# A change to a kernel

A Trainium2 kernel in raw Bass. Each change is traced through the code before it is run; then its result is given, and at the end why.

## The inputs

From the reference program:

~~~python
kernel_name = 'mk_adaln_d2_jaxref_r8_9cff30'
~~~

The reference program's inputs, by name, type and shape:

~~~text
L0_attn_x: float32 [2, 1024, 128]
L0_attn_norm_w: float32 [2, 128]
L0_attn_Win: float32 [2, 512, 128]
L0_attn_conv_w: float32 [2, 256, 4]
L0_attn_conv_b: float32 [2, 256]
L0_attn_Wx: float32 [2, 96, 256]
L0_attn_Wdt: float32 [2, 256, 64]
L0_attn_bdt: float32 [2, 256]
L0_attn_A_log: float32 [2, 256, 16]
L0_attn_Dp: float32 [2, 256]
L0_attn_Wout: float32 [2, 128, 256]
L0_ffn_Wq: float32 [128, 1024]
L0_ffn_bq: float32 [1024]
L0_ffn_Wk: float32 [128, 1024]
L0_ffn_bk: float32 [1024]
L0_ffn_Wv: float32 [128, 1024]
L0_ffn_bv: float32 [1024]
L0_ffn_Wr: float32 [128, 16]
L0_ffn_br: float32 [16]
L0_ffn_Wo: float32 [256, 128]
L0_ffn_bo: float32 [128]
L0_c: float32 [2, 128]
L0_wmod: float32 [128, 768]
L1_attn_Wqkv: float32 [384, 128]
L1_attn_bqkv: float32 [384]
L1_attn_Wr: float32 [257, 8]
L1_attn_br: float32 [257]
L1_ffn_router_w: float32 [128, 8]
L1_ffn_router_b: float32 [8]
L1_ffn_w1: float32 [8, 128, 1024]
L1_ffn_b1: float32 [8, 1024]
L1_ffn_w2: float32 [8, 512, 128]
L1_ffn_b2: float32 [8, 128]
L1_c: float32 [2, 128]
L1_wmod: float32 [128, 768]
~~~

## The kernel

This version passes the check below. Parts that the changes do not touch are left out, as marked.

~~~python
from contextlib import ExitStack
import concourse.bass as bass
from concourse import mybir
F32 = mybir.dt.float32
BF16 = mybir.dt.bfloat16
U32 = mybir.dt.uint32
ALU = mybir.AluOpType
ACT = mybir.ActivationFunctionType
AX = mybir.AxisListType
P = 128
NB = 2
SEQ = 1024
TOK = NB * SEQ
D = 128
CH = 512
NCH = TOK // CH
EPS = 1e-5
NL = 2
ED = 256
NH2 = ED // P
NS = 16
RK = 64
NCONV = 4
class Core:
    def __init__(self, nc, whole):
        self.nc = nc
        self.whole = whole
        self.sems = []
    def sb(self, stack, name, shape, dt=F32):
        return stack.enter_context(self.nc.sbuf_tensor(name, shape, dt))
    def sem(self, name):
        handle = self.nc.alloc_semaphore(name=name)
        self.sems.append(handle)
        return handle
    def reuse_semaphores(self):
        self.nc.clear_and_free_semaphores(self.sems)
        self.nc.all_engine_barrier()
        self.sems = []
def chunk(c):
    return slice(c * CH, (c + 1) * CH)
# ... lines 41 to 52 left out
        def _(sp):
            for l in range(2):
                sp.dma_start(cT[:, l, :], A[f"c{l}"]).then_inc(c_loaded, 16)
                sp.dma_start(wmod[:, l, :], A[f"wmod{l}"]).then_inc(wmod_loaded, 16)
            sp.dma_start(T["xT"][:, :], A["xT"]).then_inc(x_loaded, 16)
            sp.wait_ge(x_loaded, 16)
        @block.gpsimd
        def _(pool):
            pool.memset(T["mean_w"][:, :], 1.0 / D).then_inc(const_ready, 1)
            pool.memset(T["ones_bf"][:, :], 1.0).then_inc(const_ready, 1)
            pool.memset(T["ones"][:, :], 1.0).then_inc(const_ready, 1)
            pool.memset(T["eps"][:, :], EPS).then_inc(const_ready, 1)
            pool.memset(T["ident"][:, :], 0.0).then_inc(const_ready, 1)
            pool.wait_ge(const_ready, 5)
            pool.affine_select(out=T["ident"][:, :], in_=T["ident"][:, :], compare_op=ALU.not_equal, fill=1.0,
                               base=0, pattern=[[-1, P]], channel_multiplier=1).then_inc(const_ready, 1)
            pool.wait_ge(const_ready, 6)
            pool.tensor_copy(T["ident_bf"][:, :], T["ident"][:, :]).then_inc(const_ready, 1)
        @block.scalar
        def _(act):
            act.wait_ge(c_loaded, 32)
            act.activation(silu_c[:, :, :], cT[:, :, :], ACT.Silu).then_inc(silu_ready, 1)
        @block.tensor
        def _(pe):
            pe.wait_ge(silu_ready, 1)
            pe.wait_ge(wmod_loaded, 32)
            for l in range(2):
                for j in range(6):
                    at = (l * 6 + j) * NB
                    mm = pe.matmul(T["ps"][:, 0, at:at + NB], wmod[:, l, j * D:(j + 1) * D], silu_c[:, l, :],
                                   start=True, stop=True)
            mm.then_inc(mod_summed, 1)
# ... lines 85 to 88 left out
            dve.tensor_copy(mod[:, :, :, :].rearrange("p l j b -> p (l j b)"), T["ps"][:, 0, 0:2 * 6 * NB])\
# ... lines 90 to 102 left out
def spread_column(pe, T, column, c):
    for j in range(CH // P):
        t = c * (CH // P) + j
        mm = pe.matmul(T["ps"][:, c, j * P:(j + 1) * P], column[:, t:t + 1].broadcast_to([P, P]), T["ident"][:, :],
                       start=True, stop=True)
    return mm
def column_means(pe, T, sq, c, bank):
    for j in range(CH // P):
        t = c * (CH // P) + j
        mm = pe.matmul(T["ps"][:, bank, t:t + 1], sq[:, t * P:(t + 1) * P], T["mean_w"][:, 0:1], start=True, stop=True)
    return mm
def layernorm(nc, core, T, name, layer, part, dst, residual=None):
    x, ps, mod = T["xT"], T["ps"], T["mod"]
    NT = TOK // P
    with ExitStack() as st:
# ... lines 118 to 126 left out
        def _(pe):
            for c in range(NCH):
                if residual is not None:
                    pe.wait_ge(x_added, c + 1)
                pe.matmul(ps[:, c, :], T["mean_w"][:, :], x[:, chunk(c)], start=True, stop=True).then_inc(mean_ready, 1)
            for c in range(NCH):
                pe.wait_ge(squared, c + 1)
                mm = column_means(pe, T, sq, c, 4)
            mm.then_inc(var_ready, 1)
            pe.wait_ge(rstd_ready, 1)
            for c in range(NCH):
                spread_column(pe, T, rstd, c).then_inc(spread, 1)
        @block.scalar
        def _(act):
            for c in range(NCH):
                act.wait_ge(centred, c + 1)
                act.activation(sq[:, chunk(c)], cen[:, chunk(c)], ACT.Square).then_inc(squared, 1)
            act.wait_ge(var_ready, 1)
            act.activation(rstd[:, :], ps[:, 4, 0:NT], ACT.Sqrt, bias=T["eps"][:, 0:1]).then_inc(std_ready, 1)
            for c in range(NCH):
                b = c * CH // SEQ
                act.wait_ge(normed, c + 1)
                act.activation(dst[:, chunk(c)], cen[:, chunk(c)], ACT.Identity, bias=mod[:, layer, part, b:b + 1])\
                   .then_inc(done, 1)
        @block.vector
        def _(dve):
            if residual is not None:
                src, l, j = residual
                for c in range(NCH):
# ... lines 156 to 170 left out
def log1p_factors(degree=8):
    import numpy as np
    f = lambda e: np.log1p(e) / e
    poly = np.polynomial.chebyshev.Chebyshev.interpolate(f, degree, domain=[0, 1])\
        .convert(kind=np.polynomial.Polynomial, domain=[-1, 1], window=[-1, 1])
    s = poly.coef[-1] ** (1 / degree)
    roots = [z for z in poly.roots() if z.imag > 0]
    assert len(roots) == degree // 2
    return float(s), [(float(-s * z.real), float((s * z.imag) ** 2)) for z in roots]
def mamba_layer(nc, core, T, A, L, bc_dram):
    h, ps = T["hT"], T["ps"]
    n = f"m{L}_"
    with ExitStack() as st:
        def sb(name, shape, dt=F32):
            return core.sb(st, n + name, shape, dt)
        def sem(name):
            return core.sem(n + name)
        win = sb("win", [P, 2 * ED])
        wx = sb("wx", [P, NH2, RK + 2 * NS])
# ... lines 190 to 193 left out
        TAP, CB, BDT, DP, AL = 0, NCONV, NCONV + 1, NCONV + 2, NCONV + 3
# ... lines 195 to 202 left out
        PADW = NCONV - 1 + SEQ
# ... lines 204 to 213 left out
        BCR = slice(RK, RK + 2 * NS)
# ... lines 215 to 221 left out
        MORE_AT = 2
# ... lines 223 to 241 left out
        B_, C_ = 0, 1
        def steps(eng, b, body, first=0):
            last = b == NB - 1
            with eng.Fori(first // 2, NS // 2 - 2 * last) as i:
                for s in range(2):
                    body(b * NS + 2 * i + s, 2 * i + s, s, lambda k: True)
            if last:
                for n in range(NS - 4, NS):
                    body(b * NS + n, n, n % 2, lambda k: n + k < NS)
# ... lines 251 to 272 left out
        def _(pool):
# ... lines 274 to 283 left out
            for b in range(NB):
                own = dbc[BCR, b * SEQ:(b + 1) * SEQ]
                pool.wait_ge(dt_copied, 2 * b + 2)
                for k in range(3):
                    p = parts[BCR, k, b * SEQ:(b + 1) * SEQ]
                    if k or b:
                        pool.wait_ge(split_step, 5 * b + 2 * k)
                    pool.tensor_copy(p, own).then_inc(split_step, 1)
# ... lines 292 to 311 left out
        def _(pe):
# ... lines 313 to 320 left out
            for c in range(NCH):
                pe.wait_ge(normed, c + 1)
                for m in range(4):
                    if c == 0 and m == 0:
                        pe.wait_ge(normed, NCH)
                    if c >= 2:
# ... lines 327 to 349 left out
            def spread(v, s, turn, before):
                pe.wait_ge(rows_ready[v][s], 16 * turn)
                if not isinstance(before, int) or before:
                    pe.wait_ge(row_copied[v], before)
                for c in range(2):
                    mm = pe.matmul(ps[:, 4 + 2 * v + c, :], T["ones_bf"][0:3, :],
                                   rows[:, v, s, c * CH:(c + 1) * CH], start=True, stop=True)
                mm.then_inc(row_spread[v], 1)
            def start_sums(b):
                for m in range(NH2):
                    for c in range(2):
                        mm = pe.matmul(ps[:, 2 * m + c, :], diag_d[:, m, :], xs[:, m, chunk(2 * b + c)],
                                       start=True, stop=False, skip_group_check=True)
                mm.then_inc(y_init, 1)
# ... lines 364 to 371 left out
            for b in range(NB):
                def step(g, n, s, live):
                    turn = lambda k: (g - s) // 2 + (s + k) // 2 + 1
                    for m in range(NH2):
                        pe.wait_ge(multiplied, 2 * g + 5 + m)
                        for c in range(2):
                            mm = pe.matmul(ps[:, 2 * m + c, :], T["ident"][:, :], prod[:, s, m, c * CH:(c + 1) * CH],
                                           start=False, stop=False, skip_group_check=True)
                        if m == 0 and live(3):
                            spread(B_, 1 - s, turn(3), g + 3)
                    mm.then_inc(y_summed, 1)
                    if live(2):
                        spread(C_, s, turn(2), g + 2)
# ... lines 385 to 395 left out
        def _(act):
# ... lines 397 to 419 left out
            def exponential(u):
                q = slice(u * SEQ, (u + 1) * SEQ)
                bank = (4 + 2 * u) % 8
                act.wait_ge(dl_ready, u + 1)
                act.wait_ge(vmax, u + 1)
                act.activation(flat[:, q].rearrange("p (a t) -> p a t", a=2), ps[:, bank:bank + 2, :], ACT.Abs,
                               bias=chan[:, u % NH2, BDT:BDT + 1]).then_inc(ab_ready, 1)
                act.wait_ge(ab_ready, u + 1)
                act.activation(flat[:, q], flat[:, q], ACT.Exp, scale=-1.0).then_inc(ex_ready, 1)
# ... lines 429 to 440 left out
            def copy_row(v, s, spread, used, uses):
                act.wait_ge(row_spread[v], spread)
                act.wait_ge(used, uses)
                act.activation(bc[:, v, s, :].rearrange("p (c t) -> p c t", t=CH), ps[:, 4 + 2 * v:6 + 2 * v, :],
                               ACT.Copy).then_inc(row_copied[v], 1)
            copy_row(B_, 0, 3, drive_ready, 1)
            for b in range(NB):
                def step(g, n, s, live):
                    for m in range(NH2):
                        act.wait_ge(scanned, 2 * g + 1 + m)
                        act.activation(decay[:, s, m, :], delta[:, m, b * SEQ:(b + 1) * SEQ], ACT.Exp,
                                       scale=rate[:, m, bass.ds(n, 1)]).then_inc(decay_ready, 1)
                    if live(1):
                        copy_row(B_, 1 - s, g + 4, drive_ready, g + 2)
                    copy_row(C_, s, g + 3, multiplied, 2 * g + 2)
                steps(act, b, step)
        @block.vector
        def _(dve):
# ... lines 459 to 471 left out
            def convolve(b, m):
                n = (NCONV - 1) * (b * NH2 + m)
                t = xs[:, m, b * SEQ:(b + 1) * SEQ]
                dve.wait_ge(xc_late if b else xc_copied, 4)
                dve.tensor_scalar(t, pad[:, m, b, 0:SEQ], chan[:, m, TAP:TAP + 1], None, ALU.mult)\
                   .then_inc(conv_step, 1)
# ... lines 478 to 485 left out
            def copy_dbc(c):
                dve.wait_ge(dbc_ready, c + 1)
                dve.tensor_copy(dbc[:, chunk(c)], ps[0:RK + 2 * NS, c, :]).then_inc(dt_copied, 1)
            def positive(u):
                b, m = divmod(u, NH2)
                bank = (4 + 2 * u) % 8
                dve.wait_ge(dl_ready, u + 1)
                dve.tensor_scalar(du[:, m, b * SEQ:(b + 1) * SEQ].rearrange("p (a t) -> p a t", a=2),
                                  ps[:, bank:bank + 2, :], chan[:, m, BDT:BDT + 1], 0.0, ALU.add, ALU.max)\
                   .then_inc(vmax, 1)
            convolve(0, 0)
# ... lines 497 to 507 left out
            for k, u, i in factor_order:
# ... lines 509 to 517 left out
                dve.scalar_tensor_tensor(out=flat2[:, q], in0=hs[:, u % 2, :], scalar=factors[i][1],
                                         in1=flat2[:, q] if i else flat[:, q], op0=ALU.add, op1=ALU.mult)\
                   .then_inc(log_step, 1)
                if i == len(factors) - 1 and u % 2:
                    for v in (u - 1, u):
                        dve.wait_ge(log_step, k + v - u + 1)
# ... lines 524 to 535 left out
            def add_output(b):
                for c in range(2):
                    dve.wait_ge(out_ready, 2 * b + c + 1)
                    tt = chunk(2 * b + c)
                    dve.tensor_tensor(h[:, tt], h[:, tt], ps[:, c, :], ALU.add).then_inc(added, 1)
            def step(g, n, s, live):
                dve.wait_ge(drive_ready, g + 3)
                for m in range(NH2):
                    dve.wait_ge(decay_ready, 2 * g + 1 + m)
                    dve.wait_ge(multiplied, 2 * g + 3 + m)
                    dve.tensor_tensor_scan(hs[:, m, :], decay[:, s, m, :], drive[:, s, m, :], 0.0,
                                           ALU.mult, ALU.add).then_inc(scanned, 1)
                dve.wait_ge(row_copied[C_], g + 1)
                dve.wait_ge(y_summed, g + 1)
                for m in range(NH2):
                    dve.wait_ge(scanned, 2 * g + 5 + m)
                    dve.tensor_tensor(prod[:, s, m, :], hs[:, m, :], bc[:, C_, s, :], ALU.mult).then_inc(multiplied, 1)
            for b in range(NB):
                if b:
                    step(b * NS, 0, 0, None)
                    add_output(b - 1)
                    step(b * NS + 1, 1, 1, None)
                steps(dve, b, step, first=2 if b else 0)
                dve.wait_ge(y_init, b + 1)
                dve.wait_ge(y_summed, 2 + (b + 1) * NS)
# ... lines 561 to 564 left out
N_HEAD, N_ACT, DH = 16, 4, 64
NT_B = SEQ // P
def route_heads(nc, core, T, A):
    h, ps = T["hT"], T["ps"]
    with ExitStack() as st:
        def sb(name, shape, dt=F32):
            return core.sb(st, "r_" + name, shape, dt)
        wr, br, bo = sb("wr", [P, N_HEAD]), sb("br", [NB, N_HEAD]), sb("bo", [P, 1])
        hsum, logit, nmax = sb("hsum", [P, NB]), sb("logit", [NB, N_HEAD]), sb("nmax", [NB, 1])
# ... lines 574 to 579 left out
        def _(sp):
            sp.dma_start(wr[:, :], A["wr"]).then_inc(loaded, 16)
            for b in range(NB):
                sp.dma_start(br[b:b + 1, :], A["br"]).then_inc(loaded, 16)
            sp.dma_start(bo[:, :], A["bo"]).then_inc(loaded, 16)
            sp.wait_ge(step, 9)
            for b in range(NB):
                sp.dma_start(T["head_index"][0:1, b * N_ACT:(b + 1) * N_ACT], idx[b:b + 1, 0:N_ACT]).then_inc(moved, 16)
            sp.wait_ge(moved, 32)
        @block.tensor
        def _(pe):
            pe.wait_ge(loaded, 64)
            pe.wait_ge(step, 2)
            pe.matmul(ps[0:NB, 0, 0:N_HEAD], hsum[:, :], wr[:, :], start=True, stop=True).then_inc(pe_step, 1)
            pe.wait_ge(step, 14)
            for b in range(NB):
                mm = pe.matmul(ps[:, 1, b * N_ACT:(b + 1) * N_ACT], T["ident"][0:NB, b:b + 1].broadcast_to([NB, P]),
                               gates[:, :], start=True, stop=True)
            mm.then_inc(pe_step, 1)
        @block.scalar
        def _(act):
            act.wait_ge(step, 5)
            act.activation(dist[:, :], logit[:, :], ACT.Exp, bias=nmax[:, :], accum_out=total[:, 0:1]).then_inc(act_step, 1)
            act.wait_ge(step, 10)
            act.activation(ev[:, :], val[:, 0:N_ACT], ACT.Exp, bias=nmax[:, :], accum_out=total[:, 1:2]).then_inc(act_step, 1)
            act.activation(ez[:, :], nmax[:, :], ACT.Exp).then_inc(act_step, 1)
# ... lines 606 to 636 left out
def chosen_heads(nc, core, T, A):
    x, h, ps = T["xT"], T["hT"], T["ps"]
    with ExitStack() as st:
        def sb(name, shape, dt=F32):
            return core.sb(st, "a_" + name, shape, dt)
        def sem(name):
            return core.sem("a_" + name)
        PAIRS, TP = N_ACT // 2, 2 * NT_B
        half = [slice(0, DH), slice(DH, 2 * DH)]
# ... lines 646 to 659 left out
        q_ready, k_ready, v_ready, bo_added = sem("q"), sem("k"), sem("v"), sem("bo_added")
        scored, maxed, expd, turned = sem("scored"), sem("maxed"), sem("expd"), sem("turned")
        t_copied = [sem("t_dve"), sem("t_act")]
        weighed, inverted, normed = sem("weighed"), sem("inverted"), sem("normed")
# ... lines 664 to 686 left out
        def _(pool):
            pool.memset(v[:, :, :, DH:DH + 1], 1.0).then_inc(ones_set, 1)
# ... lines 689 to 711 left out
                    def scores(n):
                        own, t = half[n // NT_B], n % NT_B
                        pe.wait_ge(expd, TP * g + n + 1)
                        for c in range(2):
                            mm = pe.matmul(ps[:, 2 * (n % 2) + c, :], qT[own, t * P:(t + 1) * P], kT[own, c * CH:(c + 1) * CH],
                                           start=True, stop=True)
                        mm.then_inc(scored, 1)
# ... lines 719 to 751 left out
        def _(act):
# ... lines 753 to 755 left out
            for b in range(NB):
                with act.Fori(0, PAIRS) as i:
# ... lines 758 to 761 left out
                    def exps(n):
                        act.wait_ge(maxed, TP * g + n + 1)
                        act.wait_ge(turned, 2 * TP * g + 2 * n + 2)
                        act.activation(two(prob[:, n % 2, :]), ps[:, 2 * (n % 2):2 * (n % 2) + 2, :], ACT.Exp,
                                       bias=nmax[:, n % 2:n % 2 + 1]).then_inc(expd, 1)
# ... lines 767 to 776 left out
        def _(dve):
# ... lines 778 to 782 left out
            for b in range(NB):
                xb = x[:, b * SEQ:(b + 1) * SEQ]
                dve.tensor_scalar(xb, xb, T["gate_bo"][:, b:b + 1], None, ALU.add).then_inc(bo_added, 1)
                with dve.Fori(0, PAIRS) as i:
# ... lines 787 to 808 left out
                    def maxima(n):
                        dve.wait_ge(scored, TP * g + n + 1)
                        dve.wait_ge(expd, TP * g + n + 1)
                        dve.tensor_reduce(nmax[:, n % 2:n % 2 + 1], ps[:, 2 * (n % 2):2 * (n % 2) + 2, :], AX.XY, ALU.max,
                                          negate=True).then_inc(maxed, 1)
                    def normalise(n):
                        dve.wait_ge(weighed, TP * g + n + 3)
                        dve.reciprocal(rsum[:, n % 2:n % 2 + 1], ps[:, 6 + n % 2, DH:DH + 1]).then_inc(inverted, 1)
                        dve.wait_ge(inverted, TP * g + n + 1)
                        dve.tensor_scalar(o[:, n % NT_B, n // NT_B, :], ps[:, 6 + n % 2, 0:DH], rsum[:, n % 2:n % 2 + 1], None,
                                          ALU.mult).then_inc(normed, 1)
# ... lines 820 to 841 left out
NG = NB * H1
WIN = 128
NREL = 2 * WIN + 1
NP3 = 3
STACK = NP3 * NP3 * HD
BIAS_ROWS = slice(STACK, STACK + NP3)
MAX_ROWS = slice(STACK + NP3, STACK + 2 * NP3)
KPOS, KALL = STACK + NP3, STACK + 2 * NP3
Q_, KL_, KR_ = range(3)
LEFT, RIGHT, ONES = range(3)
LOWEST = -3.0e38
def relative_parts(nc, core, T, A, dram, v, wstack):
    h, ps = T["hT"], T["ps"]
    with ExitStack() as st:
        def sb(name, shape, dt=F32):
            return core.sb(st, "p_" + name, shape, dt)
        def sem(name):
            return core.sem("p_" + name)
        w, cols = sb("w", [P, 3, D]), sb("cols", [P, 4])
        bv, table, brow = sb("bv", [1, D]), sb("table", [HD + 1, NREL]), sb("brow", [1, 2])
# ... lines 862 to 887 left out
        def _(pool):
            pool.memset(consts[:, ONES, :, :], 1.0).then_inc(ones_set, 1)
            pool.wait_ge(tstep, 11)
            pool.dma_start(dram["table"].rearrange("k r n -> r k n"), tpart[:, :, :]).then_inc(wst, 16)
            for a in (Q_, KL_):
                pool.wait_ge(p1, a + 1)
                pool.tensor_tensor(full[:, a, :], full[:, a, :], part[:, a, 0, :], ALU.subtract).then_inc(r1, 1)
# ... lines 895 to 917 left out
        def _(act):
# ... lines 919 to 924 left out
            for a in range(3):
                act.wait_ge(*((r1, a + 1) if a < KR_ else (r1_late, 1)))
                act.activation(part[:, a, 1, :], full[:, a, :], ACT.Copy).then_inc(p2, 1)
            for a in range(3):
# ... lines 929 to 931 left out
        def _(dve):
# ... lines 933 to 945 left out
            dve.wait_ge(q_ready, 1)
            dve.tensor_scalar(banks(full[:, Q_, :]), ps[:, 0:4, :], cols[:, 0:1], None, ALU.add).then_inc(full_ready, 1)
            dve.wait_ge(k_ready, 1)
            dve.tensor_scalar(banks(scaled[:, :]), ps[:, 4:8, :], cols[:, 1:2], HD ** -0.5, ALU.add, ALU.mult)\
# ... lines 950 to 963 left out
def relative_attention(nc, core, T, A, dram, v, wstack, oacc):
    ps = T["ps"]
    with ExitStack() as st:
        def sb(name, shape, dt=F32):
            return core.sb(st, "l_" + name, shape, dt)
        def sem(name):
            return core.sem("l_" + name)
        TURN_AT = 5
        NSL = 4
        stack = [sb(n, [KALL, NSL, SEQ], BF16) for n in ("qs", "kl", "kr")]
        qb = sb("qb", [KPOS, 2, SEQ], BF16)
        rel = sb("rel", [P, 2, NT_B, NREL])
        band = sb("band", [P, NSL, NT_B, 3 * P])
        probT = sb("probT", [P, 2, SEQ])
        seen = sb("seen", [P, 3, NT_B])
        nmax, nparts, nrow = sb("nmax", [P, NT_B]), sb("nparts", [P, NP3 * NT_B], BF16), sb("nrow", [NP3 * NT_B, P], BF16)
        junk, inv = sb("junk", [P, 3 * P]), sb("inv", [P, NT_B])
        VAT, VW = 32, 64
        vhead = sb("vhead", [P, 2, NT_B, VAT + VW])
        outT = sb("outT", [P, CH])
        inside = sb("inside", [P, P])
        inside_set = sem("inside")
        rows_set, qb_rows_set, lowest_set = sem("rows_set"), sem("qb_rows_set"), sem("lowest")
        stack_loaded = [sem(f"stack{s}") for s in range(NSL)]
        qb_loaded, band_loaded = [sem(f"qb{s}") for s in range(2)], [sem(f"band{s}") for s in range(2)]
        rel_ready, rel_copied, rel_stored, band_step, band_ready = (sem(x) for x in ("rel", "relc", "rels", "bstep", "bready"))
        s1_ready, maxed, dstep = sem("s1"), sem("maxed"), sem("dstep")
        n_turned, n_copied, n_loaded = sem("n_turned"), sem("n_copied"), sem("n_loaded")
        s2_ready, expd, weighed = sem("s2"), sem("expd"), sem("weighed")
        inverted, normed = sem("inverted"), sem("normed")
        v_placed, out_copied, o_turned = sem("v_placed"), sem("out_copied"), sem("o_turned")
        block = st.enter_context(nc.Block())
        def rel_bank(g, k):
            return 2 + k % 4 if isinstance(g, int) and g < 2 else 7
        def stages(eng, body):
            with eng.Fori(0, NG // 4 - 1) as i:
                for q in range(4):
                    body(4 * i + q, q, lambda k: True, lambda k, n: n * i + k // (4 // n))
            for q in range(4):
                g = NG - 4 + q
                body(g, q, lambda k: g + k < NG, lambda k, n: n * (NG // 4 - 1) + k // (4 // n))
        @block.sync
        def _(sp):
            def at(g):
                return g * HD if isinstance(g, int) else sp.snap(g * HD)
            def rows(a, first, k):
                own = slice(k, k + 1) if a == Q_ else slice(0, NP3)
                return dram["rows"][a][own, bass.ds(first, HD), :].broadcast_to([NP3, HD, SEQ])
            def load_rows(dst, s, a, first, sem):
                for k in range(NP3):
                    sp.dma_start(dst[k * NP3 * HD:(k + 1) * NP3 * HD, s, :], rows(a, first, k)).then_inc(sem, 16)
            def load_qb(first, s):
                load_rows(qb, s, Q_, first, qb_loaded[s])
            def load_stack(first, s):
                for a in range(3):
                    load_rows(stack[a], s, a, first, stack_loaded[s])
            def store_rel(g, s2, reads_before):
                sp.wait_ge(rel_copied, NT_B * g + NT_B + 1)
                if reads_before is not None:
                    sp.wait_ge(band_loaded[s2], reads_before)
                sp.dma_start(dram["rel"][s2].rearrange("t (p r) -> p t r", p=P), rel[:, s2, :, :]).then_inc(rel_stored, 16)
            def load_band(g, s2, s4):
                sp.wait_ge(rel_stored, 16 * g + 16)
                flat = dram["rel"][s2]
                sp.dma_start(band[:, s4, :, 0:2 * P], flat[:, 0:P * 2 * P].rearrange("t (p c) -> p t c", p=P))\
                  .then_inc(band_loaded[s2], 16)
                sp.dma_start(band[:, s4, :, 2 * P:3 * P], flat[:, P:P + P * 2 * P].rearrange("t (p c) -> p t c", p=P)[:, :, P:2 * P])\
                  .then_inc(band_loaded[s2], 16)
            def load_max(g, s4):
                sp.wait_ge(n_copied, g + 1)
                sp.dma_start(stack[Q_][MAX_ROWS, s4, :], nrow[:, :]).then_inc(n_loaded, 16)
            sp.dma_start(qb[BIAS_ROWS, :, :], dram["const"][ONES].unsqueeze(1).broadcast_to([NP3, 2, SEQ])).then_inc(qb_rows_set, 16)
            load_qb(at(0), 0)
            load_qb(at(1), 1)
            store_rel(0, 0, None)
            for a in range(3):
                const = dram["const"][(ONES, LEFT, RIGHT)[a]]
                sp.dma_start(stack[a][BIAS_ROWS, :, :], const.unsqueeze(1).broadcast_to([NP3, NSL, SEQ])).then_inc(rows_set, 16)
                if a != Q_:
                    sp.dma_start(stack[a][MAX_ROWS, :, :], dram["const"][ONES].unsqueeze(1).broadcast_to([NP3, NSL, SEQ]))\
                      .then_inc(rows_set, 16)
            load_band(0, 0, 0)
# ... lines 1046 to 1069 left out
        def _(pool):
# ... lines 1071 to 1084 left out
            def place_v(g, s2):
                if not isinstance(g, int) or g:
                    pool.wait_ge(weighed, NT_B * g - NT_B + 2)
                pool.tensor_copy(vhead[:, s2, :, VAT:VAT + HD].unsqueeze(2), v[:, :, bass.ds(g, 1), :]).then_inc(v_placed, 1)
            def trim(g, s2, s4, reads):
                last, first = band[:, s4, :, 2 * P:3 * P], band[:, s4, :, 0:P]
                pool.wait_ge(band_loaded[s2], reads)
                pool.tensor_tensor(last, last, rel[:, s2, :, NREL - 1:NREL].broadcast_to([P, NT_B, P]), ALU.subtract)\
                    .then_inc(band_step, 1)
                pool.affine_select(out=first, in_=first, compare_op=ALU.is_ge, fill=0.0, base=0,
                                   pattern=[[0, NT_B], [1, P]], channel_multiplier=-1).then_inc(band_step, 1)
                pool.wait_ge(band_step, 2 * g + 1)
                pool.tensor_tensor(last, last, inside[:, :].unsqueeze(1).broadcast_to([P, NT_B, P]), ALU.mult)\
                    .then_inc(band_ready, 1)
            place_v(0, 0)
            for g in range(2):
                trim(g, g, g, 32)
            def body(g, q, live, per):
                if live(1):
                    place_v(g + 1, (q + 1) % 2)
                if live(2):
                    trim(g + 2, q % 2, (q + 2) % NSL, 32 * per(q + 2, 2) + 32)
            stages(pool, body)
        @block.tensor
        def _(pe):
            ident = T["ident"]
            def relative(g, k, s2, loads):
                if k == 0:
                    pe.wait_ge(qb_loaded[s2], loads)
                if k == TURN_AT and not (isinstance(g, int) and g < 3):
                    pe.wait_ge(n_copied, g - 1)
                n = NT_B * g + k
                if not isinstance(g, int) or g >= 2:
                    pe.wait_ge(rel_copied, n + 1)
                elif n >= 4:
                    pe.wait_ge(rel_copied, n - 2)
                pe.matmul(ps[:, rel_bank(g, k), 0:NREL], qb[0:KPOS, s2, k * P:(k + 1) * P], wstack[0:KPOS, :], start=True, stop=True)\
                  .then_inc(rel_ready, 1)
            def first_scores(g, t, s4, loads):
                if t == 0:
                    pe.wait_ge(stack_loaded[s4], loads)
                pe.wait_ge(maxed, NT_B * g + t + 1)
                edge = (t + 1) * P
                for c in range(2):
                    lo, hi = c * CH, (c + 1) * CH
                    cut = min(max(edge, lo), hi)
                    first = True
                    for a, x0, x1 in ((KL_, lo, cut), (KR_, cut, hi)):
                        if x1 > x0:
                            mm = pe.matmul(ps[:, c, x0 - lo:x1 - lo], stack[Q_][0:KPOS, s4, t * P:(t + 1) * P],
                                           stack[a][0:KPOS, s4, x0:x1], start=first, stop=False, skip_group_check=True)
                            first = False
                mm.then_inc(s1_ready, 1)
            def turn_max(g, relatives):
                pe.wait_ge(dstep, 6 * g + 6)
                pe.wait_ge(rel_copied, relatives + 1)
                pe.transpose(ps[0:NP3 * NT_B, 7, 0:P // 2].bitcast(BF16), nparts[:, :], T["ident_bf"][:, :])\
                  .then_inc(n_turned, 1)
            def second_scores(g, t, s4):
                if t == 0:
                    pe.wait_ge(n_loaded, 16 * g + 16)
                pe.wait_ge(expd, NT_B * g + t + 1)
                bank = 2 + 2 * (t % 2)
                for c in range(2):
                    lo, hi = c * CH, (c + 1) * CH
                    cut = min(max(t * P, lo), hi)
                    first = True
                    for a, x0, x1 in ((KR_, lo, cut), (KL_, cut, hi)):
                        if x1 > x0:
                            pe.matmul(ps[:, bank + c, x0 - lo:x1 - lo], stack[a][0:KALL, s4, t * P:(t + 1) * P],
                                      stack[Q_][0:KALL, s4, x0:x1], start=first, stop=False, skip_group_check=True)
                            first = False
                for i in range(max(t - 1, 0), min(t + 2, NT_B)):
                    blk = t - i + 1
                    mm = pe.matmul(ps[:, bank + i // 4, (i % 4) * P:(i % 4 + 1) * P], band[:, s4, i, blk * P:(blk + 1) * P],
                                   ident[:, :], start=False, stop=False, skip_group_check=True)
                mm.then_inc(s2_ready, 1)
            def weigh(g, t, s2):
                pe.wait_ge(expd, NT_B * g + t + 3)
                if t == 0:
                    pe.wait_ge(v_placed, g + 1)
                    pe.wait_ge(normed, g + 1)
                for c in range(2):
                    at = VAT - c * VAT
                    mm = pe.matmul(ps[0:VW, 6, :], vhead[:, s2, t, at:at + VW], probT[:, t % 2, c * CH:(c + 1) * CH],
                                   start=(t == 0 and c == 0), stop=False, skip_group_check=True)
                mm.then_inc(weighed, 1)
            def turn_out(g):
                pe.wait_ge(out_copied, g + 1)
                for j in range(CH // P):
                    mm = pe.transpose(ps[:, 6, j * P:(j + 1) * P], outT[:, j * P:(j + 1) * P], ident[:, :])
                mm.then_inc(o_turned, 1)
            pe.sem_inc(weighed, 2)
            pe.sem_inc(s2_ready, 4 * NT_B)
            pe.wait_ge(qb_rows_set, 16)
            for g in range(2):
                for k in range(NT_B):
                    relative(g, k, g, 16 * NP3)
            pe.wait_ge(rows_set, 80)
            for t in range(NT_B):
                first_scores(0, t, 0, 9 * 16)
                for k in range(2 * t - NT_B, 2 * t - NT_B + 2):
                    if k >= 0:
                        relative(2, k, 0, 2 * 16 * NP3)
            turn_max(0, 3 * NT_B)
            pe.wait_ge(n_copied, 1)
            second_scores(0, 0, 0)
            FIRST_AT = {0: (0, 1), 1: (None, 2), 2: (3, 4), 3: (None, 5), 4: (6, 7)}
            def body(g, q, live, per):
                s4n = (q + 1) % NSL
                def next_relative(k):
                    if live(3):
                        relative(g + 3, k, (q + 3) % 2, 16 * NP3 * (per(q + 3, 2) + 1))
                for t in range(NT_B):
                    if t < NT_B - 1:
                        second_scores(g, t + 1, q)
                    if t == TURN_AT + 1:
                        next_relative(TURN_AT)
                    early, late = FIRST_AT.get(t, (None, None)) if live(1) else (None, None)
                    if early is not None:
                        next_relative(t)
                        first_scores(g + 1, early, s4n, 9 * 16 * (per(q + 1, 1) + 1))
                    weigh(g, t, q % 2)
                    if late is not None:
                        first_scores(g + 1, late, s4n, 9 * 16 * (per(q + 1, 1) + 1))
                    if t != TURN_AT:
                        if early is None:
                            next_relative(t)
                    elif live(1):
                        turn_max(g + 1, NT_B * (g + 3) + TURN_AT if live(3) else NT_B * NG)
                if live(1):
                    second_scores(g + 1, 0, s4n)
# ... lines 1217 to 1219 left out
        def _(act):
            act.sem_inc(rel_copied, 1)
            act.sem_inc(expd, 2)
            def copy_rel(g, k, s2):
                act.wait_ge(rel_ready, NT_B * g + k + 1)
                if k == 0:
                    act.wait_ge(band_ready, g + 1)
                act.activation(rel[:, s2, k, :], ps[:, rel_bank(g, k), 0:NREL], ACT.Copy).then_inc(rel_copied, 1)
            def copy_max(g):
                act.wait_ge(n_turned, g + 1)
                if not (isinstance(g, int) and g == 0):
                    act.wait_ge(n_loaded, 16 * g)
                act.activation(nrow[:, :], ps[0:NP3 * NT_B, 7, 0:P // 2].bitcast(BF16), ACT.Copy).then_inc(n_copied, 1)
# ... lines 1233 to 1238 left out
            def exponentials(g, t):
                act.wait_ge(s2_ready, NT_B * (g + 4) + t + 1)
                act.wait_ge(weighed, NT_B * g + t + 1)
                bank = 2 + 2 * (t % 2)
                act.activation(probT[:, t % 2, :].rearrange("p (c t) -> p c t", t=CH), ps[:, bank:bank + 2, :], ACT.Exp)\
                   .then_inc(expd, 1)
            exponentials(0, 0)
            def body(g, q, live, per):
                for t in range(NT_B):
                    if t < NT_B - 1:
                        exponentials(g, t + 1)
                    if live(1) and t == TURN_AT:
                        copy_max(g + 1)
                    if live(3) and t != TURN_AT:
                        for k in ((TURN_AT, t) if t == TURN_AT + 1 else (t,)):
                            copy_rel(g + 3, k, (q + 3) % 2)
                act.wait_ge(weighed, NT_B * g + NT_B + 2)
                act.activation(outT[0:VW, :], ps[0:VW, 6, :], ACT.Copy).then_inc(out_copied, 1)
                if live(1):
                    exponentials(g + 1, 0)
            stages(act, body)
        @block.vector
        def _(dve):
            dve.wait_ge(lowest_set, 2)
            dve.sem_inc(maxed, 1)
            dve.sem_inc(normed, 1)
            def maxima(g, t, s4):
                if t == 0:
                    dve.wait_ge(band_ready, g + 3)
                dve.wait_ge(s1_ready, NT_B * g + t + 1)
                s1 = ps[:, 0:2, :].rearrange("p c t -> p (c t)")
                lo, hi = max(t - 1, 0) * P, min(t + 2, NT_B) * P
                if lo:
                    dve.tensor_reduce(seen[:, 1, t:t + 1], s1[:, 0:lo], AX.X, ALU.max)
                if hi < SEQ:
                    dve.tensor_reduce(seen[:, 2, t:t + 1], s1[:, hi:SEQ], AX.X, ALU.max)
                off = lo - (t - 1) * P
                dve.tensor_tensor_reduce(junk[:, 0:hi - lo], s1[:, lo:hi], band[:, s4, t, off:off + hi - lo], 1.0, LOWEST,
                                         ALU.add, ALU.max, seen[:, 0, t:t + 1]).then_inc(maxed, 1)
            def split_max(g):
                n = 6 * g
                dve.wait_ge(maxed, NT_B * g + NT_B + 1)
                if not (isinstance(g, int) and g == 0):
                    dve.wait_ge(n_turned, g)
                dve.tensor_reduce(nmax[:, :], seen[:, :, :].rearrange("p k t -> p t k"), AX.X, ALU.max, negate=True)\
                   .then_inc(dstep, 1)
                for k in range(NP3):
                    p = nparts[:, k * NT_B:(k + 1) * NT_B]
                    dve.wait_ge(dstep, n + 2 * k + 1)
                    dve.tensor_copy(p, nmax[:, :]).then_inc(dstep, 1)
                    if k < NP3 - 1:
                        dve.wait_ge(dstep, n + 2 * k + 2)
                        dve.tensor_tensor(nmax[:, :], nmax[:, :], p, ALU.subtract).then_inc(dstep, 1)
            def normalise(g):
                sums = ps[:, 6, :].rearrange("p (j c x) -> p c j x", j=CH // P, x=VAT)[:, 0:2, :, :]
                dve.wait_ge(o_turned, g + 1)
                dve.reciprocal(inv[:, :].rearrange("p (c j) -> p c j", c=2).unsqueeze(3), sums[:, :, :, HD:HD + 1]).then_inc(inverted, 1)
                dve.wait_ge(inverted, g + 1)
                for c in range(2):
                    half = slice(c * (CH // P), (c + 1) * (CH // P))
                    ins = dve.tensor_tensor(oacc[:, half, bass.ds(g, 1), :].rearrange("p t o d -> p t (o d)"),
                                            sums[:, c, :, 0:HD], inv[:, half].unsqueeze(2).broadcast_to([P, CH // P, HD]), ALU.mult)
                ins.then_inc(normed, 1)
            for t in range(NT_B):
                maxima(0, t, 0)
            split_max(0)
            def body(g, q, live, per):
                if live(1):
                    for t in range(NT_B):
                        maxima(g + 1, t, (q + 1) % NSL)
                    split_max(g + 1)
                normalise(g)
            stages(dve, body)
def add_heads(nc, core, T, oacc):
    x, ps = T["xT"], T["ps"]
# ... lines 1314 to 1317 left out
        def _(pe):
            for c in range(NCH):
                b, o = divmod(c, 2)
                for j in range(4):
                    mm = pe.transpose(ps[:, c, j * P:(j + 1) * P],
                                      oacc[:, 4 * o + j, b * H1:(b + 1) * H1, :].rearrange("p g d -> p (g d)"), T["ident"][:, :])
                mm.then_inc(turned, 1)
        @block.vector
        def _(dve):
            for c in range(NCH):
                b = c * CH // SEQ
                dve.wait_ge(turned, c + 1)
                dve.scalar_tensor_tensor(out=x[:, chunk(c)], in0=ps[:, c, :], scalar=T["mod"][:, 1, 2, b:b + 1],
                                         in1=x[:, chunk(c)], op0=ALU.mult, op1=ALU.add).then_inc(added, 1)
def second_attention(nc, core, T, A, dram):
    with ExitStack() as st:
        v = core.sb(st, "v1", [P, NT_B, NG, HD])
        wstack = core.sb(st, "wstack", [KPOS, NREL], BF16)
        oacc = core.sb(st, "oacc", [P, NT_B, NG, HD])
        relative_parts(nc, core, T, A, dram, v, wstack)
        relative_attention(nc, core, T, A, dram, v, wstack, oacc)
        add_heads(nc, core, T, oacc)
NE, HID = 8, 512
HF = HID // P
NT = TOK // P
ST = NT + NE - 1
BIASES = 2 * HID + D
def experts(nc, core, T, A, dram, out):
    x, h, ps = T["xT"], T["hT"], T["ps"]
    with ExitStack() as st:
        def sb(name, shape, dt=F32):
            return core.sb(st, "e_" + name, shape, dt)
        def sem(name):
            return core.sem("e_" + name)
        w1, w2 = sb("w1", [P, NE, 2 * HID]), sb("w2", [P, NE, HF, D])
        bias, bpart = sb("bias", [NE, BIASES]), sb("bpart", [NE, NP3, BIASES], BF16)
# ... lines 1354 to 1357 left out
        before = sb("before", [P, P])
# ... lines 1359 to 1375 left out
        def slot_tiles(eng, body):
            with eng.Fori(0, (ST - 3) // 2) as i:
                for u in range(2):
                    body(2 * i + u, u, i, lambda k: True)
            for j in range(ST - 3, ST):
                body(j, j % 2, j // 2, lambda k: j + k < ST)
# ... lines 1382 to 1396 left out
            def load(j, s, i, live):
                sp.wait_ge(t_ready, j + 1)
                sp.dma_start(hrow[:, s, :], dram["h_sorted"][bass.ds(j * P, P), :]).then_inc(row_loaded[s], 16)
# ... lines 1400 to 1434 left out
        def _(pe):
# ... lines 1436 to 1457 left out
            def turn(s, turns):
                pe.wait_ge(row_loaded[s], 16 * turns)
                pe.transpose(ps[:, 6, 0:P], hrow[:, s, :], ident[:, :]).then_inc(t_ready, 1)
            def expert(j):
                return pe.value_load(expert_of[0:1, bass.ds(j, 1)], min_val=0, max_val=NE - 1)
            def hidden(half, s, e, ready):
                cols = slice(half * HID, (half + 1) * HID)
                bank = ps[:, 2 * half + s, :]
                pe.matmul(bank, hx[:, s, :], w1[:, bass.ds(e, 1), cols].rearrange("p o n -> p (o n)"), start=True, stop=False)
                pe.matmul(bank, T["ones_bf"][0:NP3, :], brows[:, bass.ds(e, 1), cols].rearrange("p o n -> p (o n)"),
                          start=False, stop=True).then_inc(ready, 1)
            turn(0, 1)
# ... lines 1470 to 1514 left out
            def copy_hx(s, turned):
                act.wait_ge(t_ready, turned)
                act.activation(hx[:, s, :], ps[:, 6, 0:P], ACT.Copy).then_inc(hx_ready, 1)
            def sigmoid(s, ready, used):
                act.wait_ge(g_ready, ready)
                act.wait_ge(hid_ready, used)
                act.activation(sig[:, s, :], ps[:, 2 + s, :], ACT.Sigmoid).then_inc(sig_ready, 1)
# ... lines 1522 to 1524 left out
            def tile(j, s, i, live):
                if live(1):
                    sigmoid(1 - s, j + 2, j + 2)
                act.wait_ge(y_ready, j + 1)
                act.activation(y[:, bass.ds(j, 1), :].rearrange("p o d -> p (o d)"), ps[:, 5, 0:D], ACT.Copy).then_inc(y_copied, 1)
                if live(2):
                    copy_hx(s, j + 5)
# ... lines 1532 to 1588 left out
            def gate(s, a, sigmoids):
                dve.wait_ge(a_ready, a)
                dve.wait_ge(sig_ready, sigmoids)
                dve.tensor_tensor(hid[:, s, :], ps[:, s, :], sig[:, s, :], ALU.mult).then_inc(hid_ready, 1)
            gate(0, 1, 2)
            def tile(j, s, i, live):
                dve.wait_ge(hidT_turned, j + 1)
                dve.tensor_copy(hidT[:, s, :, :].rearrange("p f t -> p (f t)"), ps[:, 4, :]).then_inc(hidT_ready, 1)
                if live(1):
                    gate(1 - s, j + 2, j + 3)
# ... lines 1599 to 1604 left out
def build(nc, A, out):
    with ExitStack() as whole:
        core = Core(nc, whole)
        T = {}
        for name, shape, dt in [("xT", [P, TOK], F32), ("hT", [P, TOK], F32), ("mean_w", [P, P], F32),
                                ("ones", [P, P], F32), ("ones_bf", [P, P], BF16), ("ident_bf", [P, P], BF16), ("ident", [P, P], F32),
                                ("eps", [P, 1], F32), ("mod", [P, 2, 6, NB], F32), ("gates", [P, NB, N_ACT], F32),
                                ("gate_bo", [P, NB], F32), ("head_index", [1, NB * N_ACT], U32)]:
            T[name] = core.sb(whole, name, shape, dt)
        T["ps"] = whole.enter_context(nc.psum_tensor("ps", [P, 8, CH], F32))
        scratch = lambda n, shape, dt: nc.dram_tensor(n, shape, dt, kind="Internal").ap()
# ... lines 1616 to 1620 left out
        bc_dram = nc.dram_tensor("bc_parts", [3, NB, 2, NS, SEQ], BF16, kind="Internal").ap()
# ... lines 1622 to 1633 left out
def layout(inputs):
# ... lines 1635 to 1648 left out
    a.update({
        "wqkv1": wqkv1, "bv1": bqkv1[2:3], "brow": tbias[None, [0, NREL - 1]],
        "cols1": np.stack([bqkv1[0], bqkv1[1], np.tile(table[0], H1), np.tile(table[NREL - 1], H1)], axis=-1),
# ... lines 1652 to 1656 left out
    a.update({
        "wr": f("L0_ffn_Wr"), "br": f("L0_ffn_br")[None, :], "bo": f("L0_ffn_bo")[:, None],
        "wqkv_h": np.concatenate(heads, axis=-1), "bqkv_h": np.stack(biases, axis=-1), "bv_h": biases[2],
        "router_w": f("L1_ffn_router_w"), "router_b": f("L1_ffn_router_b")[None, :], "w1": f("L1_ffn_w1"),
        "biases": np.concatenate([f("L1_ffn_b1"), f("L1_ffn_b2")], 1), "w2": f("L1_ffn_w2"),
        "wo_k": f("L0_ffn_Wo").reshape(N_ACT, DH, D),
    })
    return {k: np.ascontiguousarray(v) for k, v in a.items()}
def kernel(**inputs):
    import numpy as _np
# ... lines 1667 to 1671 left out
    aps = {n: nc.dram_tensor(f"in_{n}", a.shape, _mybir.dt.from_np(a.dtype), kind="ExternalInput").ap()
           for n, a in arrays.items()}
    out = nc.dram_tensor("out_xT", (D, TOK), _mybir.dt.float32, kind="ExternalOutput").ap()
    build(nc, aps, out)
    r = _run(nc, [{f"in_{n}": a for n, a in arrays.items()}], core_ids=[0])
    return _np.ascontiguousarray(r.results[0]["out_xT"].T).reshape(NB, SEQ, D)
~~~

## The check

Each version is built for the chip and then run in the instruction-level simulator with its race detector on. The run must end, and the outputs must be finite and agree with the reference within bounds. A version can fail by a data race, a semaphore race, a deadlock, NaN or inf, wrong values, a read of memory that it has not written, or a refusal by the build. The simulator fills memory that was never written with NaN and refuses most reads of bytes that still belong to an earlier tile. The race detector takes semaphore waits and drains, with what follows from them, as order. Queue order serves between TensorE's matmuls and transposes, except in the row-tile case below; on another engine it does not order a compute instruction's write after an earlier compute instruction's read, whatever the distance. It also counts as data races, when nothing orders them, two engines on one PSUM bank and 32-partition quadrant, reads included; two matmuls from different row tiles of one tiling mode into one bank and quadrant; and two Pool instructions in which different Q7 cores both read or both write the same 16 partitions, the cores being counted from each operand's start partition. A wait on an engine's compute instruction covers its earlier compute instructions. Most reads of SBUF or PSUM bytes last written under another tensor's name are refused, padding included.

## Change 1, to the kernel above

~~~diff
--- before.py
+++ after.py
@@ -995,6 +995,8 @@
         block = st.enter_context(nc.Block())
         def rel_bank(g, k):
             return 2 + k % 4 if isinstance(g, int) and g < 2 else 7
+        def score_bank(g, t):
+            return 2 * (t % 3) if isinstance(g, int) and g == 0 else 0
         def stages(eng, body):
             with eng.Fori(0, NG // 4 - 1) as i:
                 for q in range(4):
@@ -1123,7 +1125,11 @@
             def first_scores(g, t, s4, loads):
                 if t == 0:
                     pe.wait_ge(stack_loaded[s4], loads)
-                pe.wait_ge(maxed, NT_B * g + t + 1)
+                if not isinstance(g, int) or g:
+                    pe.wait_ge(maxed, NT_B * g + t + 1)
+                elif t >= 3:
+                    pe.wait_ge(maxed, t - 1)
+                bank = score_bank(g, t)
                 edge = (t + 1) * P
                 for c in range(2):
                     lo, hi = c * CH, (c + 1) * CH
@@ -1131,7 +1137,7 @@
                     first = True
                     for a, x0, x1 in ((KL_, lo, cut), (KR_, cut, hi)):
                         if x1 > x0:
-                            mm = pe.matmul(ps[:, c, x0 - lo:x1 - lo], stack[Q_][0:KPOS, s4, t * P:(t + 1) * P],
+                            mm = pe.matmul(ps[:, bank + c, x0 - lo:x1 - lo], stack[Q_][0:KPOS, s4, t * P:(t + 1) * P],
                                            stack[a][0:KPOS, s4, x0:x1], start=first, stop=False, skip_group_check=True)
                             first = False
                 mm.then_inc(s1_ready, 1)
@@ -1181,6 +1187,7 @@
                 for k in range(NT_B):
                     relative(g, k, g, 16 * NP3)
             pe.wait_ge(rows_set, 80)
+            pe.wait_ge(rel_copied, 2 * NT_B + 1)
             for t in range(NT_B):
                 first_scores(0, t, 0, 9 * 16)
                 for k in range(2 * t - NT_B, 2 * t - NT_B + 2):
@@ -1266,13 +1273,16 @@
                 if t == 0:
                     dve.wait_ge(band_ready, g + 3)
                 dve.wait_ge(s1_ready, NT_B * g + t + 1)
-                s1 = ps[:, 0:2, :].rearrange("p c t -> p (c t)")
+                bank = score_bank(g, t)
+                s1 = ps[:, bank:bank + 2, :].rearrange("p c t -> p (c t)")
                 lo, hi = max(t - 1, 0) * P, min(t + 2, NT_B) * P
                 if lo:
                     dve.tensor_reduce(seen[:, 1, t:t + 1], s1[:, 0:lo], AX.X, ALU.max)
                 if hi < SEQ:
                     dve.tensor_reduce(seen[:, 2, t:t + 1], s1[:, hi:SEQ], AX.X, ALU.max)
                 off = lo - (t - 1) * P
+                if isinstance(g, int) and g == 0:
+                    dve.wait_ge(maxed, t + 1)
                 dve.tensor_tensor_reduce(junk[:, 0:hi - lo], s1[:, lo:hi], band[:, s4, t, off:off + hi - lo], 1.0, LOWEST,
                                          ALU.add, ALU.max, seen[:, 0, t:t + 1]).then_inc(maxed, 1)
             def split_max(g):
~~~

### Trace

1. The diff, hunk by hunk.
 - Hunk 1 adds `score_bank(g, t)`: 2 * (t % 3) when g is the Python int 0, else 0.
 - Hunk 2 changes the PE wait in `first_scores`. For g = 0, t < 3 waits on no `maxed`, and t >= 3 waits for `maxed` t - 1. Other g keep NT_B * g + t + 1. `bank` is introduced.
 - Hunk 3 moves the score matmuls to `ps[:, bank + c, ...]`.
 - Hunk 4 adds `pe.wait_ge(rel_copied, 2 * NT_B + 1)` before the g = 0 scores.
 - Hunk 5 makes `maxima` read `ps[:, bank:bank + 2, :]`, and for g = 0 adds `dve.wait_ge(maxed, t + 1)` before the instruction that writes `junk`.

2. `score_bank` by hand for g = 0: t = 0..7 gives bases 0, 2, 4, 0, 2, 4, 0, 2, so the pairs are (0,1), (2,3), (4,5). The pair never exceeds bank 5. Do writer and reader agree on it? PE calls `first_scores(0, t, ...)` and DVE `maxima(0, t, 0)`, both with the literal 0. Inside `stages`, g + 1 comes from `4 * i + q` with i a loop value, so `isinstance(g, int)` is false and both take 0. In the unrolled tail g + 1 is a nonzero int, again 0. The mapping is the same on both engines.

3. Reuse of a pair within g = 0. `dve.sem_inc(maxed, 1)` starts `maxed` at 1, and each `maxima` adds one. After maxima 0..k the value is k + 2. At t = 3 PE waits for 2, which means maxima(0,0) has finished; it reads base 0, the pair t = 3 overwrites. At t = 4 the wait is 3, covering maxima 1 on base 2. At t = 7 the wait is 6, covering maxima 4 on base 2. The two `tensor_reduce` reads carry no increment, but they precede the incrementing `tensor_tensor_reduce` on DVE, and a wait on an engine's compute instruction covers its earlier compute instructions. No PE write meets an unfinished DVE read.

4. First use of banks 2 to 5, t = 1 and t = 2. Who used them last? `rel_bank` returns `2 + k % 4` for g = 0 and 1, so PE wrote relative results there and ACT reads them in `copy_rel`. The new wait needs `rel_copied` >= 17. `act.sem_inc(rel_copied, 1)` gives 1 and sixteen copies give 17, which agrees with `store_rel`, whose g = 1 wait is 8 + 8 + 1 = 17. Every ACT read of banks 2 to 5 is therefore finished before any g = 0 score. The Trainium skill's PSUM page forbids two engines on one bank and quadrant at once, reads included. Here DVE's read at t = 1 follows `s1_ready`, which follows PE's wait, which follows ACT's copies, so the ACT and DVE reads are ordered too.

5. Can the new wait close a cycle? It asks for the copies of g = 0 and 1. Those need `rel_ready` from relatives issued earlier on PE, and `band_ready` >= g + 1, at most 2. `maxima(g)` waits for `band_ready` g + 3 and needs trim(g), so the count is offset by 2 and the g = 1 copy needs no trim. The initial increment and the ACT start-up lines 1233 to 1238 are left out, so their exact text is unseen. However, `relative(2, 0)` already waits `rel_copied` >= 17 and ACT's printed copies have no wait on `s1_ready` or `maxed`. The earlier relatives wait at most for n - 2 copies: n = 15 asks for 13. Nothing printed makes these sixteen copies depend on a score.

6. The trips of the score loop again for progress. t = 0, 1, 2 need only `stack_loaded[0]` at 144, then t = 3 needs maxima 0. DVE's maxima 0 needs `band_ready` 3, hence trim(0), and `s1_ready` 1. trim(0) needs band loads, which need `rel_stored`, which needs nine `rel_copied`. No score is on that path. From t = 4 relatives of g = 2 go to bank 7, outside 0 to 5. Their copy for k = 0 needs trim(0), already needed by maxima 0. The chain moves forward.

7. The added DVE wait. Before maxima(0,t) finishes, `maxed` is 1 + t, so `wait_ge(maxed, t + 1)` demands exactly the earlier maxima and the initial increment: t = 0 asks for 1, t = 3 asks for 4, t = 7 asks for 8. DVE alone raises `maxed`, so no foreign increment can satisfy it. What did it replace? The earlier order between successive `junk` writes went DVE, `maxed`, PE, `s1_ready`, DVE. With PE running ahead, that path is gone for g = 0, and this wait restores it. The two reduces in front of the wait write `seen[:, 1, t]` and `seen[:, 2, t]`, distinct columns per t, so they conflict with no earlier `maxima`.

8. Handing over to g = 1 and the second scores. `split_max(0)` waits `maxed` 9, all eight maxima. PE's `turn_max(0, ...)` waits `dstep` 6, after that. Then `second_scores(0, 0, 0)` writes banks 2 and 3, last read by DVE at t = 7; that read is covered. `second_scores(0, 1, 0)` writes 4 and 5, last read at t = 5, also covered. `first_scores(1, 0)` writes banks 0 and 1 after `maxed` 9, while t = 6 was their last reader. The `junk` write of maxima(1,0) follows DVE's own `maxed` 9 wait. ACT's `exponentials(0, 0)` reads banks 2 and 3 only after `s2_ready` 33, with PE's start of 32.

9. Accumulation in the newly used banks. Each bank's first matmul has `start=True`, and the second region in a bank has `start=False` on columns whose bits were just cleared, so it overwrites. At t = 3, c = 0: edge 512, cut 512, one matmul on 0:512; c = 1: cut 512, one KR matmul, first True. At t = 1, c = 0: KL 0:256 with start, KR 256:512 without. The old relative bits of columns 0:NREL in bank 2 are cleared by that start. `second_scores` starts each bank with `start=True` too, so the leftover scores do not add in. The `stop=False` groups use `skip_group_check=True`.

10. Operand legality and contents. `ps[:, bank:bank + 2, :]` keeps shape [P, 2, CH], so the `rearrange`, `s1[:, lo:hi]` and `s1[:, hi:SEQ]` are unchanged in size. Each matmul output stays in one bank. VectorE gets one PSUM input in the `tensor_tensor_reduce`, with `band` in SBUF. All 1024 columns of the pair are written before `s1_ready`: at t = 7 the edge is 1024 and KL covers both halves.

11. Weighing. The riskiest new access is the g = 0 score write into banks 2 to 5 just after ACT's relative copies; `pe.wait_ge(rel_copied, 2 * NT_B + 1)` closes it. The `junk` overwrite is closed by `dve.wait_ge(maxed, t + 1)`, and the three-way reuse by `pe.wait_ge(maxed, t - 1)`. The left-out start-up lines leave only a small doubt. The forecast is a pass.

Verdict before the run: it passes the check (chance of passing: 92 in 100).

### Result

The version passed the check.

## Why change 1 passed

A near version failed with a data race:

~~~text
RaceCondition: Single-core race (core 0)
WRITE(l_junk) without proper synchronization with prior op WRITE(l_junk) which is DVE instruction #775, but this WRITE is only synchronized with DVE instructions through #773.
Prior Instruction I-7569 : DVE TENSOR_TENSOR_REDUCE_ADD_MAX out=[dt.float32@l_junk_set:[[384, 128], [1, 256]], dt.float32@l_seen_set:[[24, 128], [1, 1]]] in=[dt.float32@ps_set:[[4096, 128], [1, 256]], dt.float32@l_band_set+128:[[12288, 128], [1, 256]], -300000000000000000000000000000000000000, 1] isa_opcode=174 verify=True op_name=TENSOR_TENSOR_REDUCE_ADD_MAX rd1_en=True subdim=0 shape=CustomDveShape.TTSS imm2=0.0 row=1 perf_max=0 stateful=False 
[cut]
~~~

From that version to this one:

~~~diff
--- before.py
+++ after.py
@@ -1282,4 +1282,6 @@
                     dve.tensor_reduce(seen[:, 2, t:t + 1], s1[:, hi:SEQ], AX.X, ALU.max)
                 off = lo - (t - 1) * P
+                if isinstance(g, int) and g == 0:
+                    dve.wait_ge(maxed, t + 1)
                 dve.tensor_tensor_reduce(junk[:, 0:hi - lo], s1[:, lo:hi], band[:, s4, t, off:off + hi - lo], 1.0, LOWEST,
                                          ALU.add, ALU.max, seen[:, 0, t:t + 1]).then_inc(maxed, 1)
~~~

The easiest place to break was `junk`, one buffer that every `tensor_tensor_reduce` in `maxima` overwrites. Before the change, order between two such writes ran through PE: `first_scores` waited for `maxed` at NT_B * g + t + 1, and DVE then waited for `s1_ready`. For g = 0 the change drops that PE wait for t < 3 and relaxes it to t - 1 afterwards, so `s1_ready` no longer implies that the previous `junk` write is finished.

The near version lacks only `dve.wait_ge(maxed, t + 1)` for g = 0. Its message names a `junk` write, DVE #775, as unordered with a later one covered only through #773. The prior's 256 columns and band offset 128 fit maxima(0, 0). The later one is likely maxima(0, 1), since the print is cut. That two DVE writes need a semaphore here is shown by the message; the check's text makes waits and drains the order.

`maxed` starts at 1 and only the `maxima` calls raise it further, so t + 1 demands precisely all earlier ones.

The PSUM reuse also holds. PE waits for `rel_copied` 17 before scoring into banks 2 to 5, and at t for `maxed` t - 1, which covers maxima t - 3, the last reader of that pair.

On a chip. No chip run of this version is shown, and a pass in the simulator leaves that open.

The trace in hindsight. The forecast was right. Step 7 decided it: it found that the order of `junk` writes had run through PE and that the added DVE wait restores it, which the near version's race confirms. Steps 3 and 4 closed the bank reuse: t = 3, 4 and 7 wait for `maxed` 2, 3 and 6, and `rel_copied` 17 is the initial 1 plus sixteen copies. Step 5 counts loosely: `rel_copied` starts at 1, so the 13 that n = 15 asks for means twelve copies, and nothing rests on the difference. Step 5 left a doubt over ACT's unprinted lines and took the `band_ready` offset of 2 from counts rather than from a printed increment; the pass settles that no hang arises in the simulator.

To carry over. When a producer is allowed to run ahead through more PSUM banks, check each single scratch buffer of the consumer, such as `junk`: its repeated writes may have been ordered only through the producer wait that was relaxed.
